# A change to a kernel

A Trainium2 kernel in raw Bass. Each change is traced through the code before it is run; then its result is given, and at the end why.

## The inputs

From the reference program:

~~~python
kernel_name = 'mk_decoder_preln_d1_seqx_r4_597c94'
~~~

The reference program's inputs, by name, type and shape:

~~~text
x: float32 [16, 256, 256]
ctx_1024: float32 [16, 256, 256]
mask_BxS2_bf0: bool [16, 256]
L0_attn_W_qk: float32 [256, 256]
L0_attn_W_v: float32 [256, 256]
L0_attn_alibi_slope: float32 [1]
L0_xattn_wq: float32 [256, 256]
L0_xattn_wk: float32 [256, 256]
L0_xattn_wv: float32 [256, 256]
L0_xattn_wfc: float32 [256, 256]
L0_ffn_w_gate: float32 [256, 8]
L0_ffn_w_gate_up: float32 [8, 256, 2048]
L0_ffn_w_down: float32 [8, 1024, 256]
~~~

## The kernel

This version passes the check below. Parts that the changes do not touch are left out, as marked.

~~~python
from contextlib import ExitStack
import numpy as np
import concourse.bass as bass
from concourse import mybir
F32 = mybir.dt.float32
F16 = mybir.dt.float16
U32 = mybir.dt.uint32
I32 = mybir.dt.int32
U8 = mybir.dt.uint8
ALU = mybir.AluOpType
ACT = mybir.ActivationFunctionType
AX = mybir.AxisListType
B, S, D = 16, 256, 256
P = 128
NT = S // P
NC = D // P
H, HD = 16, 16
HJ = H // 2
# ... lines 19 to 46 left out
WSCALE, RSCALE, ASCALE = 128.0, 32.0, 32.0
PSCALE, XSCALE = 128.0, 32.0
# ... lines 49 to 53 left out
def decoder_layer(nc, x, ctx_t_in, mask, mask_t_in, w_qk, w_v, slope, wq, wk, wv, wfc, w_gate, w_gu, w_down, out):
    with ExitStack() as stack:
        def sb(name, shape, dt=F32):
            return stack.enter_context(nc.sbuf_tensor(name, shape, dt))
        attention = ExitStack()
        def ab(name, shape, dt=F32):
            return attention.enter_context(nc.sbuf_tensor(name, shape, dt))
        def bank(name):
            return stack.enter_context(nc.psum_tensor(name, [P, 512], F32))
        def sem(name):
            return stack.enter_context(nc.semaphore(name))
        def sems(name, n=2):
            return [sem(f"{name}{i}") for i in range(n)]
# ... lines 67 to 82 left out
        wg_sb = sb("wg_sb", [P, NC, E])
        wg_split = sb("wg_split", [P, 2, NC, E], F16)
        WQK, WK, WV1, WQ, WV2, WFC = range(6)
        HI, LO = 0, 1
        x_res = sb("x_res", [P, B * NT, D])
# ... lines 88 to 93 left out
        sum1 = sb("sum1", [P, NT])
# ... lines 95 to 101 stand in the diff
        rstd3 = sb("rstd3", [P, NT])
# ... lines 103 to 198 left out
        q_lo = ab("q_lo", [P, NC, S], F16)
        k_hi = ab("k_hi", [P, NC, S], F16)
        k_lo = ab("k_lo", [P, NC, S], F16)
        w_split = ab("w_split", [P, 6, 2, NC, D], F16)
        Q_ROWS, MASK_ROW, MAX_ROW = 2 * HD, 6 * HD, 6 * HD + 1
        k_stack = ab("k_stack", [P, 2, 2, HJ, S], F16)
        q_stack = ab("q_stack", [P, 2, HJ, S], F16)
        v_aug = ab("v_aug", [P, 2, NT, H, 32])
# ... lines 207 to 215 stand in the diff
        wgu_sb, wd_sb = [], []
        for j in range(STREAMS):
            wgu_sb.append(sb(f"wgu_sb{j}", [P, 2, NC * 2 * F], F16))
            wd_sb.append(sb(f"wd_sb{j}", [P, 2, FC * D], F16))
        rows = sb("rows", [P, STREAMS, 2 * D], F16)
# ... lines 221 to 228 left out
        second = x_res[:].rearrange("p t d -> p (t d)").bitcast(F16)
# ... lines 230 to 237 left out
        s_ring = [bank(f"s_ring{i}") for i in range(2)]
        t_ring = [bank(f"t_ring{i}") for i in range(2)]
        pv = bank("pv")
        front = [bank(f"front{i}") for i in range(2)]
        tail = bank("tail")
# ... lines 243 to 247 left out
        def bank_v(n):
            return pv if isinstance(n, int) and n < 2 else front[0]
        down_banks = [s_ring[0], pv]
        consts_loaded, slope_loaded, gate_loaded = map(sem, "consts_loaded slope_loaded gate_loaded".split())
        raw_loaded = sems("raw_loaded", 6)
        pool_const = sem("pool_const")
        q_zeroed, mask_rows_set, alibi_set, alibi_masked = map(
            sem, "q_zeroed mask_rows_set alibi_set alibi_masked".split())
        w_hi = sem("w_hi")
        w_lo = sem("w_lo")
        mask_set = sem("mask_set")
        rows_set = sem("rows_set")
        x_loaded, ctx_loaded = sems("x_loaded"), sems("ctx_loaded")
        ln1_step, ln1_var, ln1_rstd, ln1_done = map(sem, "ln1_step ln1_var ln1_rstd ln1_done".split())
        ln2_step, ln2_var, ln2_rstd, ln2_done = map(sem, "ln2_step ln2_var ln2_rstd ln2_done".split())
        xnt_ps, xnt_sb, xnt_lo, q1_ps, q1_sb, v1_ps, v1_sb = map(
            sem, "xnt_ps xnt_sb xnt_lo q1_ps q1_sb v1_ps v1_sb".split())
        sc_ps, s1_step, nmax1_sb, p1_sb, rsum1_sb = map(sem, "sc_ps s1_step nmax1_sb p1_sb rsum1_sb".split())
        p1t_ps, p1t_sb, at_ps, x1_sb = map(sem, "p1t_ps p1t_sb at_ps x1_sb".split())
        xn2t_ps, xn2t_sb, xn2t_lo, ctxt_sb, ctxt_lo = map(sem, "xn2t_ps xn2t_sb xn2t_lo ctxt_sb ctxt_lo".split())
        q_ps, qhi_sb, qlo_sb, k_ps, khi_sb, klo_sb = map(sem, "q_ps qhi_sb qlo_sb k_ps khi_sb klo_sb".split())
        v2_ps, v2_sb = sem("v2_ps"), sem("v2_sb")
        k_stacked, q_stacked = sems("k_stacked"), sems("q_stacked")
        K_STACKS, Q_STACKS = 7, 4
# ... lines 272 to 278 stand in the diff
            sem, "xn3_hi xn3_lo xn3t_in gate_ps gate_step logits_sb gexp_sb".split())
        chosen_sb, rank_ps, place_step, rank_sb, entry_sb, pos_sb = map(
            sem, "chosen_sb rank_ps place_step rank_sb entry_sb pos_sb".split())
        scattered, entry_free, normed_out = sems("scattered"), sem("entry_free"), sems("normed_out")
        piece_in = sems("piece_in")
        piece_hi, piece_split, piece_out = map(sem, "piece_hi piece_split piece_out".split())
        slot_step, table_sb, fill_step = map(sem, "slot_step table_sb fill_step".split())
        entry_in, row_sb, place_sb, y_out = sems("entry_in", STREAMS), sem("row_sb"), sem("place_sb"), sem("y_out")
# ... lines 287 to 289 left out
        gu_ps, silu_sb, act_sb = map(sem, "gu_ps silu_sb act_sb".split())
        ahi_sb, alo_sb, down_ps, y0_sb, y1_sb, act_used = map(sem, "ahi_sb alo_sb down_ps y0_sb y1_sb act_used".split())
        zeroed, pads_out, stream_out, k_zeroed, ones_set = map(sem, "zeroed pads_out stream_out k_zeroed ones_set".split())
        act_passed, vec_passed, pool_passed, sp_passed = map(sem, "act_passed vec_passed pool_passed sp_passed".split())
# ... lines 294 to 309 left out
        def _(sp):
# ... lines 311 to 329 left out
            sp.dma_start(wg_sb[:], w_gate.rearrange("(c p) n -> p c n", p=P)).then_inc(gate_loaded, 16)
# ... lines 331 to 335 left out
            def store_normed(c, p):
                sp.wait_ge(xn3_lo, c + 2)
                sp.dma_start(normed[bass.ds(c * S, S)].rearrange("(t p) d -> p t d", p=P), xn3_h[:, p]
                             ).then_inc(normed_out[p], 16)
            def transpose_normed(c, p):
                sp.wait_ge(xn3_lo, c + 2)
                sp.sem_inc(sp_passed, 1)
                sp.wait_ge(gate_ps, c + 1)
# ... lines 344 to 349 stand in the diff
                for i in range(CHUNKS):
# ... lines 351 to 370 left out
            for p in range(2):
                sp.wait_ge(k_zeroed, p + 1)
                sp.dma_start(q_stack[MASK_ROW:MASK_ROW + 1, p], row_const[0:HJ, 0]).then_inc(rows_set, 16)
                for r in range(2):
                    sp.dma_start(k_stack[MAX_ROW + r:MAX_ROW + r + 1, p, r], row_const[0:HJ, 1]).then_inc(rows_set, 16)
            sp.wait_ge(mask_rows_set, 1)
            sp.dma_start(mask_rows, mask_h[:]).then_inc(rows_set, 16)
            for p in range(2):
                sp.sem_inc(normed_out[p], 16)
            sp.sem_inc(xn3t_in, 32)
            sp.wait_ge(zeroed, 1)
            sp.dma_start(normed[B * S:B * S + SLOT], xn3_h[:, 1, 0]).then_inc(pads_out, 16)
            sp.dma_start(out[B * S:B * S + SLOT], xn3_h[:, 1, 0].bitcast(F32)).then_inc(pads_out, 16)
# ... lines 384 to 411 left out
            def stack_max(s, p):
                sp.wait_ge(nmt_sb, s + 1)
# ... lines 414 to 422 left out
            def load_down(e, j, cond=None):
# ... lines 424 to 429 stand in the diff
                    load_next(b + 4, p)
# ... lines 431 to 493 left out
            def transpose_rows(j, g):
# ... lines 495 to 500 stand in the diff
            for j in range(STREAMS):
                entries_at(j, j)
            sp.wait_ge(piece_out, 16 * CHUNKS * B)
            first = expert(0)
            load_gate_up(first, 0)
# ... lines 506 to 508 left out
                entries_at(STREAMS + j, j)
# ... lines 510 to 515 stand in the diff
                if j == 2:
# ... lines 517 to 530 left out
            def slot(s, j, g, weights, ahead):
# ... lines 532 to 538 left out
                if ahead:
                    sp.wait_ge(row_sb, s + STREAMS + 1)
                    if isinstance(s, int) and s + 2 * STREAMS >= FULL:
# ... lines 542 to 547 stand in the diff
                    transpose_normed(B - 1, 1)
# ... lines 549 to 569 left out
        @block.gpsimd
# ... lines 571 to 576 stand in the diff
            def f_norm1(n, p):
# ... lines 578 to 580 left out
                pool.sem_inc(pool_passed, 1)
                for t in range(NT):
                    o = nc.gpsimd.tensor_scalar(xn[:, t], x_in[:, p, t], moments[:, 0, t, 0:1], rstd[:, 0, t:t + 1],
                                                ALU.subtract, ALU.mult)
# ... lines 585 to 635 left out
            def scatter_first(c, p, u):
                pool.wait_ge(scattered[1 - p], 64 * u + (FILL if p == 0 else 0))
                pool.sem_inc(entry_free, 1)
                pool.wait_ge(entry_sb, 2 * c + 2)
                pool.wait_ge(pos_sb, c + 1)
                pool.sem_inc(pool_passed, 1)
# ... lines 642 to 646 left out
            def rest(src, halves, ready, lo, n):
                pool.wait_ge(ready, n + 1)
                nc.gpsimd.tensor_tensor(halves[:, LO], src[:], halves[:, HI], ALU.subtract).then_inc(lo, 1)
            def xn_rest(n):
                rest(xn_t, xn_h, xnt_sb, xnt_lo, n)
            def ctx_rest(n):
                rest(ctx_t, ctx_h, ctxt_sb, ctxt_lo, n)
# ... lines 654 to 663 stand in the diff
                pool.sem_inc(pool_passed, 1)
                for c in range(0, CHUNK, LOCKED):
                    o = nc.gpsimd.tensor_tensor(w_halves[:, i, 1, c:c + LOCKED], w_scaled[:, i, c:c + LOCKED],
                                                w_halves[:, i, 0, c:c + LOCKED], ALU.subtract)
# ... lines 668 to 735 left out
            def gather(s, j, g):
# ... lines 737 to 740 left out
                pool.sem_inc(pool_passed, 1)
# ... lines 742 to 752 left out
            def scatter_results(s, j, g):
# ... lines 754 to 756 left out
                pool.sem_inc(pool_passed, 1)
# ... lines 758 to 790 left out
            for s in range(2 * STREAMS):
# ... lines 792 to 801 left out
                if s == 3:
                    xn3_rest(B - 1, 1)
                    pool.wait_ge(stream_out, 16 * B)
                    pool.wait_ge(pads_out, 32)
# ... lines 806 to 835 left out
        def _(act):
            def copy(to, frm):
                return nc.scalar.activation(to, frm, ACT.Copy)
            def as_chunks(bank_):
                return bank_[:].rearrange("p (c n) -> p c n", c=NC)
            act.wait_ge(ones_set, 1)
            for p in range(2):
                nc.scalar.activation(k_stack[:, p].rearrange("p r j q -> p (r j q)").bitcast(F32),
                                     ones[:, 0:1].to_broadcast([P, HJ * S]), ACT.Copy, scale=0.0).then_inc(k_zeroed, 1)
            def weight_hi(i):
                act.wait_ge(raw_loaded[i], 16)
                nc.scalar.activation(w_split[:, i, HI], w_raw[:, i], ACT.Copy, scale=PSCALE).then_inc(w_hi, 1)
            weight_hi(WQK)
            def f_xnt(n):
                act.wait_ge(xnt_ps, n + 1)
                nc.scalar.activation(xn_t[:], as_chunks(bank_a(n)), ACT.Copy, scale=XSCALE)
                nc.scalar.activation(xn_h[:, HI], as_chunks(bank_a(n)), ACT.Copy, scale=XSCALE).then_inc(xnt_sb, 1)
            def f_q1(n):
                act.wait_ge(q1_ps, n + 1)
                nc.scalar.activation(q1_t[:], as_chunks(bank_a(n)), ACT.Copy, scale=UNSCALE).then_inc(q1_sb, 1)
            def f_v1(n):
                act.wait_ge(v1_ps, n + 1)
                nc.scalar.activation(v1[:], as_chunks(bank_b(n)), ACT.Copy, scale=UNSCALE).then_inc(v1_sb, 1)
# ... lines 859 to 863 left out
            def f_probs_t(n):
                act.wait_ge(p1t_ps, n + 1)
                copy(p1_t[:], bank_a(n)[:, 0:3 * P].rearrange("p (b q) -> p b q", b=3)).then_inc(p1t_sb, 1)
            def f_xn2t(n):
                act.wait_ge(xn2t_ps, n + 1)
                nc.scalar.activation(xn2_t[:], as_chunks(bank_a(n)), ACT.Copy, scale=XSCALE)
                nc.scalar.activation(xn2_h[:, HI], as_chunks(bank_a(n)), ACT.Copy, scale=XSCALE).then_inc(xn2t_sb, 1)
            def f_ctxt(n, p, u):
# ... lines 872 to 875 left out
                nc.scalar.activation(ctx_h[:, HI], ctx_in[:, p], ACT.Copy, scale=XSCALE).then_inc(ctxt_sb, 1)
            def f_q(n, q, u):
# ... lines 878 to 880 left out
                nc.scalar.activation(q_hi[:], as_chunks(bank_b(n)), ACT.Copy, scale=HSCALE * UNSCALE).then_inc(qhi_sb, 1)
            def f_k(n, q, u):
# ... lines 883 to 885 left out
                nc.scalar.activation(k_hi[:], as_chunks(bank_b(n)), ACT.Copy, scale=UNSCALE).then_inc(khi_sb, 1)
            def f_v2(n, p):
# ... lines 888 to 894 stand in the diff
                nc.scalar.activation(nmax_t[:], s_ring[0][0:H, 0:S], ACT.Copy, scale=MAX_Q).then_inc(nmt_sb, 1)
            def h_exp(b, g, r):
# ... lines 897 to 899 left out
                elif r == 0 and g == 0:
                    act.wait_ge(mask_set, 1)
                act.sem_inc(act_passed, 1)
                nc.scalar.activation(probs_t[:, g % 2, r], t_ring[r][:].rearrange("p (j q) -> p j q", j=2),
                                     ACT.Exp, bias=mask_bias[:, g % 2, bass.ds(b, 1)]).then_inc(exp_sb, 1)
            def h_out(b, p, jp):
# ... lines 906 to 920 stand in the diff
            def split_hi(k, i, p, u):
                act.wait_ge(piece_in[p], 16 * CHUNKS * u)
                if isinstance(k, int) and k == 0:
                    act.wait_ge(w_lo, 2 * i + 2)
                elif i == 0:
                    act.wait_ge(piece_split, CHUNKS * k)
                    act.wait_ge(piece_out, 16 * CHUNKS * k)
                nc.scalar.activation(w_halves[:, i, 0], w_piece[:, p, i], ACT.Copy, scale=WSCALE)
                nc.scalar.activation(w_scaled[:, i], w_piece[:, p, i], ACT.Copy, scale=WSCALE).then_inc(piece_hi, 1)
# ... lines 930 to 985 left out
            def before_last():
# ... lines 987 to 1008 left out
# ... lines 1009 to 1014 stand in the diff
# ... lines 1015 to 1038 left out
                f_v2(1, 1)
# ... lines 1040 to 1048 stand in the diff
            def act_round(s, f):
# ... lines 1050 to 1055 left out
                copy(act_hi[:, f], act_t[:, f % 2]).then_inc(ahi_sb, 1)
# ... lines 1057 to 1070 left out
            def slot(s, j):
                first = isinstance(s, int) and s == 0
                for f in range(FP):
# ... lines 1074 to 1076 left out
                    nc.scalar.activation(silu_g[:, f % 2], gu_ring[f][:, 0:2 * SLOT], ACT.Silu,
                                         scale=1 / (WSCALE * RSCALE)).then_inc(silu_sb, 1)
# ... lines 1079 to 1086 left out
            act.wait_ge(nmt_sb, B)
# ... lines 1088 to 1111 left out
        def _(vec):
            def stats_of(src, st, step):
                vec.sem_inc(vec_passed, 1)
# ... lines 1115 to 1117 left out
            def aggregate(k, st, mo, step):
                vec.wait_ge(step, LN_STEPS * k + 1)
                vec.sem_inc(vec_passed, 1)
# ... lines 1121 to 1154 left out
            def f_sums(n):
                vec.wait_ge(p1_sb, n + 1)
                nc.vector.reciprocal(rsum1[:], sum1[:]).then_inc(rsum1_sb, 1)
# ... lines 1158 to 1174 left out
            def f_q(n):
                vec.wait_ge(qhi_sb, n + 1)
                nc.vector.scalar_tensor_tensor(q_lo[:], bank_b(n)[:].rearrange("p (c n) -> p c n", c=NC),
                                               HSCALE * UNSCALE, q_hi[:], ALU.mult, ALU.subtract).then_inc(qlo_sb, 1)
            def f_k(n):
                vec.wait_ge(khi_sb, n + 1)
                nc.vector.scalar_tensor_tensor(k_lo[:], bank_b(n)[:].rearrange("p (c n) -> p c n", c=NC), UNSCALE,
                                               k_hi[:], ALU.mult, ALU.subtract).then_inc(klo_sb, 1)
            def h_max(s, n0, n1):
                for n in range(n0, n1):
                    vec.wait_ge(s_ps, 16 * s + n + 1)
# ... lines 1186 to 1211 stand in the diff
                                               residual(c), ALU.mult, ALU.add).then_inc(x2_sb, 1)
# ... lines 1213 to 1217 left out
            def t_var3(c):
                vec.wait_ge(ln3_step, LN_STEPS * c + 2)
                nc.vector.tensor_scalar(var_eps3[:], moments3[:, :, 1], 1 / (RSCALE * RSCALE), EPS_LN / (RSCALE * RSCALE),
                                        ALU.mult, ALU.add).then_inc(ln3_var, 1)
# ... lines 1222 to 1226 left out
            def t_norm3(c):
                vec.wait_ge(xn3_lo, c + 1)
# ... lines 1229 to 1234 left out
            def t_shift(c):
                vec.wait_ge(gate_step, GATE_STEPS * c + 1)
                nc.vector.tensor_tensor(logits[:], gate_logits(), lmax[:].unsqueeze(2).to_broadcast([P, NT, E]),
                                        ALU.subtract).then_inc(logits_sb, 1)
# ... lines 1239 to 1244 left out
            def t_sum_recip(c):
                vec.wait_ge(gate_step, GATE_STEPS * c + 2)
                nc.vector.reciprocal(grec[:], gsum[:]).then_inc(gate_step, 1)
# ... lines 1248 to 1251 left out
            def t_top(c):
                vec.wait_ge(gate_step, GATE_STEPS * c + 4)
                vec.sem_inc(vec_passed, 1)
                for t in range(NT):
                    nc.vector.max(top_v[:, t], gprob[:, t]).then_inc(gate_step, 1)
            def t_top_index(c):
                vec.wait_ge(gate_step, GATE_STEPS * c + 6)
                vec.sem_inc(vec_passed, 1)
# ... lines 1260 to 1277 left out
            def t_den_recip(c):
                vec.wait_ge(gate_step, GATE_STEPS * c + 11)
                nc.vector.reciprocal(gdenr[:], gden1[:]).then_inc(gate_step, 1)
# ... lines 1281 to 1290 left out
            def t_rows(c, p):
                vec.wait_ge(entry_free, c + 1)
                vec.sem_inc(vec_passed, 1)
# ... lines 1294 to 1313 left out
            def t_next_row(c):
                vec.wait_ge(place_step, PLACE_STEPS * c + 1)
                nc.vector.tensor_tensor(next_row[:], next_row[:], tail[:, NT * E:(NT + 1) * E], ALU.add
                                        ).then_inc(rank_sb, 1)
# ... lines 1318 to 1330 left out
            def t_place(c, p):
# ... lines 1332 to 1334 left out
                t_pos(c)
# ... lines 1336 to 1345 stand in the diff
                if s:
# ... lines 1347 to 1425 left out
            nc.vector.memset(early_past[:], float(EARLY))
# ... lines 1427 to 1440 stand in the diff
                vec.wait_ge(w_hi, i + 1)
                nc.vector.scalar_tensor_tensor(w_split[:, i, LO], w_raw[:, i], PSCALE, w_split[:, i, HI],
                                               ALU.mult, ALU.subtract).then_inc(w_lo, 1)
            def query_zero():
                nc.vector.memset(q_stack[:], 0.0).then_inc(q_zeroed, 1)
            def masks():
                vec.wait_ge(consts_loaded, 16 * CONST_LOADS)
                nc.vector.tensor_scalar(mask_h[:], mask_u8[:], MASK_K, None, ALU.mult).then_inc(mask_rows_set, 1)
                nc.vector.tensor_scalar(mask_bias[:], mask_t8[:], MASK_BIAS, None, ALU.mult).then_inc(mask_set, 1)
            def alibi_scale():
                vec.wait_ge(slope_loaded, 16)
                vec.wait_ge(pool_const, 19)
                nc.vector.tensor_scalar(alibi[:], alibi[:], slope_sb[:, 0:1], None, ALU.mult).then_inc(alibi_set, 1)
            def fill_rows():
# ... lines 1455 to 1457 left out
                nc.vector.tensor_scalar(fill_i[:], fill_i[:], SLOT - 1, None, ALU.bitwise_and).then_inc(fill_step, 1)
# ... lines 1459 to 1464 stand in the diff
                weight_rest(0)
# ... lines 1466 to 1500 left out
                h_max(0, 7, 12)
# ... lines 1502 to 1510 stand in the diff
                step[0] += 1
                ins.then_inc(slot_step, 1)
                vec.wait_ge(slot_step, step[0])
            def count_rows(tokens):
                vec.wait_ge(rank_sb, tokens)
                then(nc.vector.tensor_tensor(count[:], next_row[0:1], region0[0:1], ALU.subtract))
# ... lines 1517 to 1622 left out
            def act_rest(s, f):
                vec.wait_ge(ahi_sb, FP * s + f + 1)
                nc.vector.tensor_tensor(act_lo[:, f], act_t[:, f % 2], act_hi[:, f], ALU.subtract).then_inc(alo_sb, 1)
            def slot_rows(s, j, g):
                vec.wait_ge(entry_in[j], 16 * g + (48 if isinstance(s, int) and s >= FULL else 16))
                vec.sem_inc(vec_passed, 1)
                nc.vector.tensor_copy(row_i[:, j:j + 1], slot_entry[:, bass.ds(s, 1), ROW]).then_inc(row_sb, 1)
            def slot_places(s, j):
                if not isinstance(s, int) or s >= STREAMS:
                    vec.wait_ge(y_out, 16 * (s - STREAMS + 1))
                vec.sem_inc(vec_passed, 1)
# ... lines 1634 to 1637 left out
            def result(s, j):
# ... lines 1639 to 1642 left out
                nc.vector.tensor_scalar(y_sb[:, j], down_banks[j % 2][:, 0:D], slot_gate[:, j:j + 1], None, ALU.mult
                                        ).then_inc(y1_sb, 1)
            def last_tail(s, f):
# ... lines 1646 to 1652 stand in the diff
                    t_norm3(B - 1)
# ... lines 1654 to 1663 left out
            def slot(s, j, g, more):
                first = isinstance(s, int) and s == 0
                for f in range(FP):
# ... lines 1667 to 1674 left out
                    if f == 2 and j % 2 == 0 and not first:
# ... lines 1676 to 1681 left out
                            slot_rows(s + STREAMS, j, g + 1)
# ... lines 1683 to 1689 stand in the diff
                h_max(b + 1, 0, 4)
# ... lines 1691 to 1697 left out
                h_max(b + 1, 12, 16)
# ... lines 1699 to 1705 stand in the diff
                t_logits(b - 1)
# ... lines 1707 to 1718 left out
        def _(pe):
            def transpose(to, frm):
                return nc.tensor.transpose(to, frm, ident[0:frm.shape[0], 0:frm.shape[0]])
            def transpose_tiles(bank_, src):
                for t in range(NT):
                    for c in range(NC):
                        o = transpose(bank_[:, c * S + t * P:c * S + (t + 1) * P], src[:, t, c * P:(c + 1) * P])
                return o
# ... lines 1727 to 1741 left out
            pe.sem_inc(gate_ps, 1)
            pe.wait_ge(pool_const, 19)
            def weights(n, w):
                if isinstance(n, int) and n == 0:
                    pe.wait_ge(w_lo, w + 1)
            def f_xnt(n):
                pe.wait_ge(ln1_done, n + 1)
                if not isinstance(n, int) or n > 1:
                    pe.wait_ge(v2_sb, n)
# ... lines 1751 to 1807 left out
            def f_v2(n):
                weights(n, WV2)
                weights(n, WFC)
                if isinstance(n, int) and n == 1:
                    pe.wait_ge(v2_sb, 1)
# ... lines 1813 to 1817 left out
            def h_scores(s, p, u, n0, n1):
                for n in range(n0, n1):
                    qt, j = n // HJ, n % HJ
                    later = not isinstance(s, int)
                    if n == 0:
                        pe.wait_ge(k_stacked[p], 16 * K_STACKS * (u + 1))
# ... lines 1824 to 1835 stand in the diff
                                             start=True, stop=True)
                    o.then_inc(s_ps, 1)
            def h_max(s):
                pe.wait_ge(smax, 16 * s + 16)
                for qt in range(NT):
                    o = transpose(s_ring[0][0:H, qt * P:(qt + 1) * P], nmax[:, qt].rearrange("p r j -> p (r j)"))
                o.then_inc(nmt_ps, 1)
            def h_scores_t(b, p, g, r):
                jp, kt = g // 2, g % 2
# ... lines 1845 to 1853 left out
            def h_values(b, p, g):
                jp, kt = g // 2, g % 2
                pe.wait_ge(exp_sb, 16 * b + 2 * g + 2)
                if g == 0:
                    pe.wait_ge(v2_sb, b + 1)
                if kt == 0 and (not isinstance(b, int) or b > 0 or jp >= 1):
                    pe.wait_ge(o_sb, 4 * b + jp)
                for r in range(2):
                    for jj in range(2):
                        q = 32 * (2 * r + jj)
                        o = nc.tensor.matmul(pv[q:q + 32, 0:S],
# ... lines 1865 to 1895 stand in the diff
                pe.wait_ge(xn3t_in, 16 * c + 48)
                products = [(r, w, k) for r, w in ((HI, HI), (LO, HI), (HI, LO)) for k in range(NC)]
                for t in range(NT):
                    for i, (r, w, k) in enumerate(products):
                        o = nc.tensor.matmul(tail[:, t * E:(t + 1) * E], xn3_t[:, t, NC * r + k], wg_split[:, w, k],
                                             start=(i == 0), stop=(i == len(products) - 1))
                o.then_inc(gate_ps, 1)
            def t_rank(c):
                pe.wait_ge(chosen_sb, c + 1)
                nc.tensor.matmul(tail[:, 0:NT * E], tri[:], chosen[:].rearrange("p t e -> p (t e)"),
                                 start=True, stop=False)
                nc.tensor.matmul(tail[:, E:2 * E], ones[:], chosen[:, 0], start=False, stop=True)
                nc.tensor.matmul(tail[:, NT * E:(NT + 1) * E], ones[:], chosen[:, 0], start=True, stop=False)
                nc.tensor.matmul(tail[:, NT * E:(NT + 1) * E], ones[:], chosen[:, 1], start=False, stop=True
# ... lines 1910 to 1921 stand in the diff
                    pe.wait_ge(max_stacked[p], 16 * h + 16)
                    h_scores_t(b, p, 0, 0)
# ... lines 1924 to 1931 stand in the diff
                    h_scores_t(b, p, 1, 0)
# ... lines 1933 to 1936 left out
                if c:
                    t_fc(b - 1)
# ... lines 1939 to 2020 left out
                if c:
# ... lines 2022 to 2033 stand in the diff
                h_scores(b + 1, q, h + p, 0, 2)
# ... lines 2035 to 2067 left out
                h_scores(b + 1, q, h + p, 14, 15)
# ... lines 2069 to 2074 stand in the diff
                f_k(0)
# ... lines 2076 to 2097 left out
                h_scores(0, 0, 0, 14, 16)
# ... lines 2099 to 2111 stand in the diff
                    pe.wait_ge(exp_sb, 16 * B - 3 + f)
                products = [(c, w, r) for c in range(NC) for w, r in ((HI, HI), (HI, LO), (LO, HI))]
# ... lines 2114 to 2132 left out
            def down(s, j, g, f):
                pe.wait_ge(alo_sb, FP * s + f + 1)
                if f == 0:
                    pe.wait_ge(wd_in[j], 16 * g + 16)
# ... lines 2137 to 2143 stand in the diff
                mixed = isinstance(s, int) and s >= FULL
# ... lines 2145 to 2155 left out
                for k in range(2):
                    for i, (a, w) in enumerate(products):
                        tile_ = 2 * f + k
                        o = nc.tensor.matmul(down_banks[j % 2][:, 0:D], a[:, f, k * SLOT:(k + 1) * SLOT],
                                             wd_sb[j][:, w, tile_ * D:(tile_ + 1) * D], start=(tile_ == 0 and i == 0),
                                             stop=(tile_ == FC - 1 and i == len(products) - 1))
                o.then_inc(down_ps if f == FP - 1 else act_used, 1)
# ... lines 2163 to 2172 stand in the diff
                if s == 4 and f == 1:
# ... lines 2174 to 2176 left out
            def slot(s, j, g):
# ... lines 2178 to 2180 left out
                for f in range(FP):
# ... lines 2182 to 2187 left out
                    elif not isinstance(s, int) or s > 0:
                        down(s - 1, (j - 1) % STREAMS, g - (0 if j else 1), FP - 2 + f)
# ... lines 2190 to 2197 stand in the diff
                    h_scores_t(b, 1, g, 0)
# ... lines 2199 to 2206 stand in the diff
                        t_fc_rest(b - 1)
# ... lines 2208 to 2226 left out
def kernel(x, ctx_1024, mask_BxS2_bf0, L0_attn_W_qk, L0_attn_W_v, L0_attn_alibi_slope, L0_xattn_wq, L0_xattn_wk,
           L0_xattn_wv, L0_xattn_wfc, L0_ffn_w_gate, L0_ffn_w_gate_up, L0_ffn_w_down):
    import concourse.bacc as bacc
# ... lines 2230 to 2238 stand in the diff
    aps = {k: nc.dram_tensor(f"in_{k}", v.shape, mybir.dt.from_np(v.dtype), kind="ExternalInput").ap()
           for k, v in given.items()}
    out = nc.dram_tensor("out", (B * S + SLOT, D), F32, kind="ExternalOutput").ap()
    decoder_layer(nc, **aps, out=out)
    r = run_bass_kernel_spmd(nc, [{f"in_{k}": v for k, v in given.items()}], core_ids=[0])
    return r.results[0]["out"][:B * S].reshape(B, S, D)
~~~

## The check

Each version is built for the chip and then run in the instruction-level simulator with its race detector on. The run must end, and the outputs must be finite and agree with the reference within bounds. A version can fail by a data race, a semaphore race, a deadlock, NaN or inf, wrong values, a read of memory that it has not written, or a refusal by the build. The simulator fills memory that was never written with NaN and refuses most reads of bytes that still belong to an earlier tile. The race detector takes semaphore waits and drains, with what follows from them, as order. Queue order serves between TensorE's matmuls and transposes, except in the row-tile case below; on another engine it does not order a compute instruction's write after an earlier compute instruction's read, whatever the distance. It also counts as data races, when nothing orders them, two engines on one PSUM bank and 32-partition quadrant, reads included; two matmuls from different row tiles of one tiling mode into one bank and quadrant; and two Pool instructions in which different Q7 cores both read or both write the same 16 partitions, the cores being counted from each operand's start partition. A wait on an engine's compute instruction covers its earlier compute instructions. Most reads of SBUF or PSUM bytes last written under another tensor's name are refused, padding included.

## Change 1, to the kernel above

~~~diff
--- before.py
+++ after.py
@@ -95,7 +95,6 @@
         rsum1 = sb("rsum1", [P, NT])
         nmax = sb("nmax", [P, NT, 2, HJ])
         nmax_t = sb("nmax_t", [H, S], F16)
-        rden = sb("rden", [P, NT, HJ // 2, 4])
         stats3 = sb("stats3", [P, NT, 6])
         moments3 = sb("moments3", [P, NT, 2])
         var_eps3 = sb("var_eps3", [P, NT])
@@ -207,9 +206,9 @@
         probs_t = ab("probs_t", [P, 2, 2, 2, S])
         o_nh = ab("o_nh", [P, 2, NC, S], F16)
         o_t = ab("o_t", [P, 2, HJ // 2, S])
-        o_n = ab("o_n", [P, NT, D])
-        o_nt = ab("o_nt", [P, NC, S])
-        xn3 = o_n
+        o_num = ab("o_num", [P, NC, S])
+        o_den = ab("o_den", [P, NC, S])
+        xn3 = o_den[:].rearrange("p c q -> p (c q)").rearrange("p (t d) -> p t d", t=NT)
         xn3_h = ab("xn3_h", [P, 2, NT, 2 * D], F16)
         xn3_t = ab("xn3_t", [P, NT, 2 * NC, P], F16)
         attention.close()
@@ -272,7 +271,7 @@
         s_ps, smax, nmt_ps, nmt_sb = map(sem, "s_ps smax nmt_ps nmt_sb".split())
         max_stacked = sems("max_stacked")
         st_ps, exp_sb, pv_ps, o_sb = map(sem, "st_ps exp_sb pv_ps o_sb".split())
-        oq_ps, on_step, on_sb, ont_ps, ont_sb, ont_lo = map(sem, "oq_ps on_step on_sb ont_ps ont_sb ont_lo".split())
+        on_in, on_step, on_sb, ont_sb, ont_lo = map(sem, "on_in on_step on_sb ont_sb ont_lo".split())
         fc_ps, x2_sb, ln3_step, ln3_var, ln3_rstd, ln3_done = map(
             sem, "fc_ps x2_sb ln3_step ln3_var ln3_rstd ln3_done".split())
         xn3_hi, xn3_lo, xn3t_in, gate_ps, gate_step, logits_sb, gexp_sb = map(
@@ -344,6 +343,17 @@
                 sp.sem_inc(sp_passed, 1)
                 sp.dma_start_transpose(xn3_t[:].rearrange("p t a n -> p (t a) n"),
                                        xn3_h[:, p].rearrange("p t d -> p (t d)")).then_inc(xn3t_in, 16)
+            def fetch_out(c, p):
+                sp.wait_ge(o_sb, 4 * c + 4)
+                sp.sem_inc(sp_passed, 1)
+                sp.wait_ge(ont_lo, c + 1)
+                sp.sem_inc(sp_passed, 1)
+                sp.dma_start(o_num[:].rearrange("p c q -> p (c q)"),
+                             o_t[0:P:2, p].rearrange("p j q -> p (j q)")).then_inc(on_in, 16)
+                sp.wait_ge(xn3_lo, c + 1)
+                sp.sem_inc(sp_passed, 1)
+                sp.dma_start(o_den[:].rearrange("p c q -> p (c q)"),
+                             o_t[1:P:2, p].rearrange("p j q -> p (j q)")).then_inc(on_in, 16)
             def load_pieces(b, k, p):
                 if not isinstance(b, int) or b >= 2:
                     sp.wait_ge(piece_hi, CHUNKS * (b - 1))
@@ -424,6 +434,8 @@
                 sp.dma_start(wd_sb[j][:], down_split[bass.ds(e, 1)].rearrange("e p a n -> p (e a) n"), cond=cond
                              ).then_inc(wd_in[j], 16)
             def iteration(b, p, h, c, t, s, f, n):
+                if c and f:
+                    fetch_out(b - 1, 1 - p)
                 if n:
                     load_pieces(b + 3, h + 1 + p, 1 - p)
                 if f and (not isinstance(b, int) or b + 4 < B):
@@ -495,6 +507,7 @@
                 sp.wait_ge(rows_in[j], 16 * g + 16)
                 sp.sem_inc(sp_passed, 1)
                 sp.dma_start_transpose(rows_t[:, j], rows[:, j]).then_inc(rows_t_in[j], 16)
+            fetch_out(B - 3, 1)
             sp.wait_ge(table_sb, 1)
             sp.wait_ge(scattered[1], 64 * (EARLY_TOKENS // 2) + 16)
             sp.wait_ge(scattered[0], 64 * (EARLY_TOKENS - EARLY_TOKENS // 2))
@@ -510,6 +523,7 @@
             sp.wait_ge(max_stacked[1], 16 * (B // 2))
             load_down(first, 0)
             sp.wait_ge(exp_sb, 16 * (B - 1))
+            fetch_out(B - 2, 0)
             transpose_rows(0, 0)
             transpose_rows(1, 0)
             for j in range(1, STREAMS):
@@ -542,6 +556,7 @@
                         half_entries_at(s + 2 * STREAMS, j)
                     else:
                         entries_at(s + 2 * STREAMS, j)
+            fetch_out(B - 1, 1)
             for s in range(2 * STREAMS):
                 if s == 2:
                     store_stream(B - 1)
@@ -571,6 +586,7 @@
         def _(pool):
             pool.sem_inc(entry_free, 1)
             pool.sem_inc(xn3_lo, 1)
+            pool.sem_inc(ont_lo, 1)
             def rsqrt_norm1(n):
                 pool.wait_ge(ln1_var, n + 1)
                 nc.gpsimd.tensor_tensor(rstd[:, 0], var_eps[:, 0], half_neg[:], ALU.pow).then_inc(ln1_rstd, 1)
@@ -654,10 +670,10 @@
             def xn2_rest(n):
                 rest(xn2_t, xn2_h, xn2t_sb, xn2t_lo, n)
             def out_rest(c):
-                rest(o_nt, o_nh, ont_sb, ont_lo, c)
+                rest(o_num, o_nh, ont_sb, ont_lo, c)
             def xn3_rest(c, p):
                 pool.wait_ge(xn3_hi, c + 1)
-                nc.gpsimd.tensor_tensor(xn3_h[:, p, :, D:2 * D], xn3[:], xn3_h[:, p, :, 0:D], ALU.subtract
+                nc.gpsimd.tensor_tensor(xn3_h[:, p, :, D:2 * D], xn3, xn3_h[:, p, :, 0:D], ALU.subtract
                                         ).then_inc(xn3_lo, 1)
             def split_lo(k, i):
                 pool.wait_ge(piece_hi, CHUNKS * k + i + 1)
@@ -888,7 +904,7 @@
                 act.wait_ge(v2_ps, n + 1)
                 if not isinstance(n, int) or n >= 2:
                     act.wait_ge(pv_ps, 8 * n - 8)
-                nc.scalar.activation(v_aug[:, p, :, :, 0:HD], bank_v(n)[:].rearrange("p (t h d) -> p t h d", t=NT, h=H),
+                nc.scalar.activation(v_aug[:, p, :, :, 0:2 * HD:2], bank_v(n)[:].rearrange("p (t h d) -> p t h d", t=NT, h=H),
                                      ACT.Copy, scale=UNSCALE).then_inc(v2_sb, 1)
             def h_max(s):
                 act.wait_ge(nmt_ps, s + 1)
@@ -906,15 +922,14 @@
                 act.wait_ge(pv_ps, 8 * b + 2 * jp + 2)
                 copy(o_t[:, p, jp], pv[:, 0:S]).then_inc(o_sb, 1)
             def t_ont(c):
-                act.wait_ge(ont_ps, c + 1)
-                nc.scalar.activation(o_nt[:], as_chunks(tail), ACT.Copy, scale=XSCALE)
-                nc.scalar.activation(o_nh[:, HI], as_chunks(tail), ACT.Copy, scale=XSCALE).then_inc(ont_sb, 1)
+                act.wait_ge(on_sb, c + 1)
+                copy(o_nh[:, HI], o_num[:]).then_inc(ont_sb, 1)
             def t_xn3(c, p, u):
                 act.wait_ge(ln3_done, c + 1)
                 act.wait_ge(normed_out[p], 16 * u + 16)
                 act.wait_ge(xn3t_in, 16 * c + 16)
                 act.sem_inc(act_passed, 1)
-                copy(xn3_h[:, p, :, 0:D], xn3[:]).then_inc(xn3_hi, 1)
+                copy(xn3_h[:, p, :, 0:D], xn3).then_inc(xn3_hi, 1)
             def t_gate(c):
                 act.wait_ge(logits_sb, c + 1)
                 nc.scalar.activation(gexp[:], logits[:], ACT.Exp, scale=1 / (RSCALE * PSCALE)).then_inc(gexp_sb, 1)
@@ -1009,6 +1024,11 @@
                 t_gate(b - 1)
                 h_out(b, p, 3)
                 h_max(b + 1)
+            def gate_hi():
+                act.wait_ge(gate_loaded, 16)
+                nc.scalar.activation(wg_split[:, HI], wg_sb[:], ACT.Copy, scale=PSCALE).then_inc(w_hi, 1)
+            def pads_ready():
+                act.wait_ge(pads_out, 32)
             def first_fronts():
                 weight_hi(1)
                 f_ctxt(0, 0, 0)
@@ -1040,9 +1060,8 @@
                 split_hi(1, 1, 1, 1)
                 split_hi(1, 2, 1, 1)
                 f_xn2t(1)
-                act.wait_ge(gate_loaded, 16)
-                nc.scalar.activation(wg_split[:, HI], wg_sb[:], ACT.Copy, scale=PSCALE).then_inc(w_hi, 1)
-                act.wait_ge(pads_out, 32)
+                gate_hi()
+                pads_ready()
                 h_max(0)
                 f_q(1, 0, 1)
             attention_loop(act, first_fronts, iteration)
@@ -1186,26 +1205,15 @@
                     nc.vector.tensor_reduce(nmax[:, n // HJ, :, n % HJ],
                                             s_ring[n % 2][:].rearrange("p (r k) -> p r k", r=2),
                                             AX.X, ALU.max, negate=True).then_inc(smax, 1)
-            def query_major(bank_):
-                return bank_[:].rearrange("p (j c w) -> p j c w", j=HJ // 2, w=32)
-            def t_recip(c, qt, bank_):
-                vec.wait_ge(oq_ps, 2 * c + qt + 1)
-                nc.vector.reciprocal(rden[:, qt], query_major(bank_)[:, :, :, HD]).then_inc(on_step, 1)
-            def t_divide(c, qt, bank_):
-                if qt == 0:
-                    vec.wait_ge(xn3_lo, c + 1)
-                vec.wait_ge(on_step, 2 * c + qt + 1)
-                for r in range(2):
-                    m = nc.vector.tensor_tensor(
-                        o_n[:, qt, r * P:(r + 1) * P].rearrange("p (j c d) -> p j c d", c=2, d=HD),
-                        query_major(bank_)[:, :, 2 * r:2 * r + 2, 0:HD],
-                        rden[:, qt, :, 2 * r:2 * r + 2].unsqueeze(3).to_broadcast([P, HJ // 2, 2, HD]), ALU.mult)
-                m.then_inc(on_sb, 1)
-            def t_norm(c, first, second):
-                t_recip(c, 0, first)
-                t_recip(c, 1, second)
-                t_divide(c, 0, first)
-                t_divide(c, 1, second)
+            def t_recip(c):
+                vec.wait_ge(on_in, 32 * c + 32)
+                nc.vector.reciprocal(o_den[:], o_den[:]).then_inc(on_step, 1)
+            def t_divide(c):
+                vec.wait_ge(on_step, c + 1)
+                nc.vector.scalar_tensor_tensor(o_num[:], o_num[:], XSCALE, o_den[:], ALU.mult, ALU.mult).then_inc(on_sb, 1)
+            def t_norm(c):
+                t_recip(c)
+                t_divide(c)
             def t_add(c):
                 vec.wait_ge(fc_ps, c + 1)
                 nc.vector.scalar_tensor_tensor(residual(c), tail[:].rearrange("p (t d) -> p t d", t=NT), UNSCALE,
@@ -1336,10 +1344,8 @@
                 t_pos_i(c, p)
             def iteration(b, p, h, c, t, s, f, n):
                 if c:
-                    t_recip(b - 1, 0, s_ring[0])
-                    t_recip(b - 1, 1, s_ring[1])
-                    t_divide(b - 1, 0, s_ring[0])
-                    t_divide(b - 1, 1, s_ring[1])
+                    t_recip(b - 1)
+                    t_divide(b - 1)
                 if n:
                     f_stats1(b + 3, 1 - p, h + 1 + p)
                     f_aggr1(b + 3)
@@ -1427,14 +1433,12 @@
             nc.vector.memset(early_used[:], 0.0)
             nc.vector.memset(odd_row[:], float(DUMMY))
             nc.vector.memset(xn3_h[:, 1, 0], 0.0).then_inc(zeroed, 1)
-            nc.vector.memset(v_aug[:, 0], 0.0).then_inc(slot_step, 1)
+            nc.vector.memset(v_aug[:, 0], 1.0)
             f_stats1(0, 0, 0)
             f_aggr1(0)
             f_var1(0)
             def value_ones():
-                nc.vector.memset(v_aug[:, 1], 0.0).then_inc(slot_step, 1)
-                vec.wait_ge(slot_step, 2)
-                nc.vector.memset(v_aug[:, :, :, :, HD:HD + 1], 1.0)
+                nc.vector.memset(v_aug[:, 1], 1.0)
             def first_norm():
                 normalise(x_in[:, 0], xn, 0, moments[:, 0], rstd[:, 0], ln1_rstd, ln1_done)
             def weight_rest(i):
@@ -1459,6 +1463,10 @@
                 vec.wait_ge(fill_step, 2)
                 nc.vector.tensor_scalar(fill[:, :, ROW], fill_i[:], float(B * S), None, ALU.add
                                         ).then_inc(fill_step, 1)
+            def gate_lo():
+                vec.wait_ge(w_hi, 7)
+                nc.vector.scalar_tensor_tensor(wg_split[:, LO], wg_sb[:], PSCALE, wg_split[:, HI], ALU.mult,
+                                               ALU.subtract).then_inc(w_lo, 1)
             def first_fronts():
                 value_ones()
                 first_norm()
@@ -1502,9 +1510,7 @@
                 f_norm2(1)
                 h_max(0, 12, 16)
                 f_q(1)
-                vec.wait_ge(w_hi, 7)
-                nc.vector.scalar_tensor_tensor(wg_split[:, LO], wg_sb[:], PSCALE, wg_split[:, HI], ALU.mult, ALU.subtract
-                                               ).then_inc(w_lo, 1)
+                gate_lo()
             attention_loop(vec, first_fronts, iteration)
             step = [2]
             def then(ins):
@@ -1646,7 +1652,7 @@
                 if s == 0 and f == 2:
                     t_place(B - 2, 0)
                 if s == 1 and f == 0:
-                    t_norm(B - 1, tail, pv)
+                    t_norm(B - 1)
                 if s == 2 and f == 2:
                     t_stream(B - 1)
                 if s == 2 and f == 3:
@@ -1683,7 +1689,7 @@
                 act_rest(s, FP - 1)
             def last_maxima():
                 b = B - 2
-                t_norm(b - 1, tail, s_ring[1])
+                t_norm(b - 1)
                 early_table(0)
                 early_table(1)
                 early_table(2)
@@ -1699,7 +1705,7 @@
                 t_choose(b - 1, 1)
             def last_attention():
                 b = B - 1
-                t_norm(b - 1, front[0], s_ring[1])
+                t_norm(b - 1)
                 t_place(b - 2, 1)
                 t_stream(b - 1)
                 t_norm3(b - 1)
@@ -1824,12 +1830,8 @@
                         pe.wait_ge(q_stacked[p], 16 * Q_STACKS * (u + 1))
                     if n >= 2:
                         pe.wait_ge(smax, 16 * s + n - 1)
-                    elif n == 0 and (later or 1 < s < B - 1):
-                        pe.wait_ge(on_sb, 2 * s - 3)
-                    elif n == 0 and s > 0:
+                    elif n == 0 and (later or s > 0):
                         pe.wait_ge(nmt_sb, s)
-                    elif n == 1 and (later or s > 1):
-                        pe.wait_ge(on_sb, 2 * s - 2)
                     for r in range(2):
                         o = nc.tensor.matmul(s_ring[n % 2][:, r * S:(r + 1) * S],
                                              q_stack[:, p, j, qt * P:(qt + 1) * P], k_stack[:, p, r, j],
@@ -1865,31 +1867,13 @@
                                              v_aug[:, p, kt, HJ * r + 2 * jp + jj],
                                              probs_t[:, g % 2, r, jj], start=(kt == 0), stop=(kt == 1))
                 o.then_inc(pv_ps, 1)
-            def t_half(c, p, qt, bank_):
-                pe.wait_ge(o_sb, 4 * c + 4)
-                if not isinstance(c, int) or c < B - 3:
-                    if qt == 0:
-                        pe.wait_ge(nmt_sb, c + 2)
-                elif c == B - 2:
-                    pe.wait_ge(v2_sb, B)
-                elif c > 0:
-                    pe.wait_ge(rank_sb, c)
-                for jp in range(HJ // 2):
-                    o = transpose(bank_[:, jp * P:(jp + 1) * P], o_t[:, p, jp, qt * P:(qt + 1) * P])
-                o.then_inc(oq_ps, 1)
-            def t_queries(c, p, second):
-                t_half(c, p, 0, tail)
-                t_half(c, p, 1, second)
-            def t_ont(c):
+            def t_fc(c):
                 if not isinstance(c, int) or c > 0:
                     pe.wait_ge(rank_sb, c)
-                pe.wait_ge(on_sb, 2 * c + 2)
-                transpose_tiles(tail, o_n).then_inc(ont_ps, 1)
-            def t_fc(c):
                 pe.wait_ge(ont_sb, c + 1)
                 project(tail, o_nh, WFC, 0, OF_HI, start=True)
             def t_fc_rest(c):
-                pe.wait_ge(ont_lo, c + 1)
+                pe.wait_ge(ont_lo, c + 2)
                 project(tail, o_nh, WFC, 0, OF_LO, stop=True)
                 project(tail, o_nh, WFC, 1, OF_HI + OF_LO, start=True, stop=True).then_inc(fc_ps, 1)
             def t_gate(c):
@@ -1910,12 +1894,8 @@
                                  ).then_inc(rank_ps, 1)
             def iteration(b, p, h, c, t, s, f, n):
                 q = 1 - p
-                if c:
-                    t_half(b - 1, q, 0, s_ring[0])
                 if f:
                     f_xnt(b + 2)
-                if c:
-                    t_half(b - 1, q, 1, s_ring[1])
                 if f:
                     f_k(b + 2)
                 if t:
@@ -1924,8 +1904,6 @@
                     h_scores_t(b, p, 0, 1)
                 if f:
                     f_q1(b + 2)
-                if c:
-                    t_ont(b - 1)
                 if f:
                     f_k_rest(b + 2)
                 if t:
@@ -2022,12 +2000,9 @@
                     t_rank(b - 1)
             def before_last():
                 b, p, q, h = B - 2, 0, 1, B // 2 - 1
-                t_half(b - 1, q, 0, tail)
-                t_half(b - 1, q, 1, s_ring[1])
                 pe.wait_ge(max_stacked[p], 16 * h + 16)
                 h_scores_t(b, p, 0, 0)
                 h_scores_t(b, p, 0, 1)
-                t_ont(b - 1)
                 h_scores_t(b, p, 1, 0)
                 t_fc(b - 1)
                 h_scores_t(b, p, 1, 1)
@@ -2069,6 +2044,8 @@
                 h_values(b, p, 7)
                 h_scores(b + 1, q, h + p, 15, 16)
                 h_max(b + 1)
+            def gate_ready():
+                pe.wait_ge(w_lo, 7)
             def first_fronts():
                 f_xnt(0)
                 f_q1(0)
@@ -2099,13 +2076,13 @@
                 f_q(1)
                 h_max(0)
                 f_q_rest(1)
-                pe.wait_ge(w_lo, 7)
+                gate_ready()
             attention_loop(pe, first_fronts, iteration)
             def gate_up(s, j, f):
                 if not isinstance(s, int) or s > 0:
                     pe.wait_ge(act_sb, FP * (s - 1) + f + 1)
                 elif f == 0:
-                    pe.wait_ge(on_sb, 2 * B - 2)
+                    pe.wait_ge(v2_sb, B)
                 elif f == 1:
                     pe.wait_ge(qlo_sb, B)
                 else:
@@ -2137,7 +2114,7 @@
                     if isinstance(s, int) and s == 0:
                         pe.wait_ge(nmt_sb, B)
                     elif isinstance(s, int) and s == 1:
-                        pe.wait_ge(on_sb, 2 * B)
+                        pe.wait_ge(o_sb, 4 * B)
                     else:
                         pe.wait_ge((y0_sb, y1_sb)[j % 2], 2 * g + j // 2)
                 products = ((act_hi, HI), (act_lo, HI), (act_hi, LO))
@@ -2163,10 +2140,6 @@
             def last_tail(s, f):
                 if s == 0 and f == 1:
                     t_rank(B - 2)
-                if s == 0 and f == 3:
-                    t_queries(B - 1, 1, pv)
-                if s == 1 and f == 1:
-                    t_ont(B - 1)
                 if s == 2 and f == 1:
                     t_fc(B - 1)
                     t_fc_rest(B - 1)
@@ -2190,8 +2163,6 @@
             before_last()
             def last_attention():
                 b = B - 1
-                t_half(b - 1, 0, 0, front[0])
-                t_half(b - 1, 0, 1, s_ring[1])
                 t_rank(b - 2)
                 pe.wait_ge(max_stacked[1], 16 * (B // 2))
                 for g in range(HJ):
@@ -2199,8 +2170,6 @@
                     h_scores_t(b, 1, g, 1)
                     if g > 0:
                         h_values(b, 1, g - 1)
-                    if g == 1:
-                        t_ont(b - 1)
                     if g == 2:
                         t_fc(b - 1)
                     if g == 3:
@@ -2230,9 +2199,11 @@
     from concourse.bass_utils import run_bass_kernel_spmd
     def by_head(w):
         return w.T.reshape(D, 2, HJ // 2, 2, HD).transpose(0, 3, 1, 4, 2).reshape(D, D)
+    def by_pair(w):
+        return w.T.reshape(2, 2, 2, 2, HD, D).transpose(2, 0, 3, 4, 1, 5).reshape(D, D)
     given = {"x": x, "ctx_t_in": np.swapaxes(ctx_1024, 1, 2), "mask": mask_BxS2_bf0, "mask_t_in": mask_BxS2_bf0.T,
              "w_qk": L0_attn_W_qk, "w_v": L0_attn_W_v.T, "slope": L0_attn_alibi_slope, "wq": by_head(L0_xattn_wq),
-             "wk": by_head(L0_xattn_wk), "wv": L0_xattn_wv.T, "wfc": L0_xattn_wfc.T, "w_gate": L0_ffn_w_gate,
+             "wk": by_head(L0_xattn_wk), "wv": L0_xattn_wv.T, "wfc": by_pair(L0_xattn_wfc), "w_gate": L0_ffn_w_gate,
              "w_gu": L0_ffn_w_gate_up, "w_down": L0_ffn_w_down}
     given = {k: np.ascontiguousarray(v) for k, v in given.items()}
     nc = bacc.Bacc("TRN2", target_bir_lowering=False, num_devices=1)
~~~

### Trace

1. Diff, in order.
- SBUF: `rden`, `o_n` and `o_nt` go; `o_num` and `o_den` [P, NC, S] come; `xn3` becomes a view of `o_den`.
- Semaphores: `oq_ps` and `ont_ps` go; `on_in` comes.
- SP: `fetch_out(c, p)` is added, with calls in the loop and for B-3, B-2 and B-1.
- Pool: an initial `ont_lo` increment; `out_rest` reads `o_num`; `xn3_rest` reads the view.
- ACT: `f_v2` writes even columns of `v_aug`; `t_ont` copies `o_num`; gate helpers are split out.
- Vector: `t_recip`/`t_divide` work on SBUF. The `v_aug` memsets are now 1.0 and lose two `slot_step` increments and one wait. `gate_lo` is split out.
- PE: `t_half`, `t_queries` and `t_ont` go; waits change in `h_scores`, `t_fc`, `t_fc_rest`, `gate_up` and `down`.
- Host: `by_pair` reorders wfc.

2. Does the layout match the new weight order? `h_values` puts head 8r+2jp+jj at PSUM rows q=32(2r+jj). `v_aug` now holds value d in column 2d and 1.0 in column 2d+1, so row q+2d is a numerator and q+2d+1 the denominator. `o_t[0:P:2, p]` is 64 rows of 4*256=1024 elements, and the destination is 128 rows of 512. Source row k=16(2r+jj)+d fills destination rows 2k (jp 0,1) and 2k+1 (jp 2,3). With jp=2a+c, the partition is 64r+32jj+2d+a and the chunk is c. `by_pair` splits features as (r, a, c, jj, d) and transposes to (c, r, jj, d, a), whose row is 128c+64r+32jj+2d+a. The two agree for every r, a, c, jj and d.

3. Are the differing DMA shapes [128,512] and [64,1024] acceptable? Both hold 65536 fp32 elements. Both keep the partition in dim 0; the source steps two rows there and no later dim crosses partitions, as the Trainium skill's DMA rules ask. The kernel already copies `row_const[0:HJ, 0]` into a one-partition slice of `q_stack`, so differing shapes are met elsewhere. No fault is printed.

4. Is the scale kept? `t_divide` forms `o_num * XSCALE * o_den` after the reciprocal. `t_ont` copies that to the fp16 half and `out_rest` subtracts the half. `UNSCALE` in the projection still fits. The operands are SBUF, full partitions, fp32: legal for Vector.

5. `fetch_out` order. For c=0, `o_sb` >= 4, `ont_lo` >= 1 (Pool's initial increment), `xn3_lo` >= 1 (initial). For c=7, `ont_lo` >= 8 means `out_rest(6)` is done. It waited on `ont_sb` 7, so ACT's read of `o_num` is also done. `xn3_lo` >= 8 means `xn3_rest(6)` is done; that follows `xn3_hi`, so ACT's read of the `o_den` view is closed. For c=15 the counts are 16 in both. `t_recip(c)` waits for 32c+32, the full total of both DMAs. The next pair cannot start before `ont_lo` moves past that wait, so the shared semaphore is not filled early.

6. Who protects `o_t[:, p]` when b writes it again after b-2? ACT's `t_ont(b-2)` waits `on_sb` b-1, which follows the Vector wait on `on_in`; it runs in trip b-1, ahead of `h_out(b)` on ACT. The DMA reads are therefore complete. `t_norm3(c)` overwrites `o_den` only after `fc_ps`, which needs `ont_sb`, hence `on_sb`: `t_divide`'s read is closed.

7. Do the fetches cover all trips? In the loop, c and f give b=1..13, so 0..12. The explicit calls give 13, 14, 15. Complete.

8. PE waits. `s_ring[0]` is last read by ACT for `nmt_sb`, which n==0 waits for. `s_ring[1]` was last read by the maxima, and PE's `h_max(s-1)` waited `smax` 16s. The removed transposes were the other users. `t_fc` takes over `rank_sb` c for `tail`. `t_fc_rest` uses c+2, matching the initial `ont_lo` increment. `gate_up` round 0 waits `v2_sb` B for `front[0]`; `down` at s=1 waits `o_sb` 4B for `pv`. Nothing printed contradicts these.

9. Are the new `v_aug` memsets ordered before ACT's writes? The memsets precede `first_norm` on Vector, whose `ln1_done` is what PE's `f_xnt(0)` waits for. A wait on an engine's compute instruction covers its earlier compute instructions, and `v2_ps` descends from it. All columns are written 1.0 first, so odd columns are defined.

10. The removed increments: which waits go with them? Formerly `nc.vector.memset(v_aug[:, 0], 0.0).then_inc(slot_step, 1)` made 1 and the memset in `value_ones` made 2, checked by `vec.wait_ge(slot_step, 2)`. After the loop stands, unchanged, `step = [2]`. Then `then(ins)` does `step[0] += 1`, `ins.then_inc(slot_step, 1)`, `vec.wait_ge(slot_step, step[0])`.

11. By hand after the change: `slot_step` is 0 after the fronts. The first `then` sets step to 3, raises the semaphore to 1 and waits for 3. Vector stops there, and later `then` calls lie behind that wait. Could another increment supply the missing 2? The base 2 equals exactly the two removed increments, and the diff adds none. An unseen extra one would have left the old exact count wrong. The other changed helpers raise other semaphores, such as `w_lo`, `w_hi` and `on_step`, not `slot_step`.

12. Is `then` reached? `count_rows` calls it. Its caller is in left-out lines, but the routing table after the loop (`early_table(0)` in `last_maxima`) is the natural user, and SP waits on `table_sb`. With Vector stuck, SP, Pool and the expert stage never proceed.

13. Weighing: layout, scales, buffer reuse and DMA counts hold. The stale base `step = [2]` leaves a wait for 3 on a semaphore that reaches only 1, on every schedule. No earlier race was found in the attention loop. The forecast is a hang on Vector when the table is first built.

Verdict before the run: it deadlocks (chance of passing: 6 in 100).

### Result

The version deadlocked.

~~~text
DeadlockException: Deadlock detected!
simulate(): machine quiescent with 54 timeline(s) still parked — deadlock:
  core 0 I-10217: parked on SemWait { wait: SyncWait { sync_type: semaphore, id: 164, ant_name: Some("smax"), wait_mode: sem_ge_imm, wait_value: Some(241), wait_reg: None }, receive_overhead_ns: 29 }
  core 0 I-3960: parked on SemWait { wait: SyncWait { sync_type: semaphore, id: 181, ant_name: Some("ln3_var"), wait_mode: sem_ge_imm, wait_value: Some(14), wait_reg: None }, receive_overhead_ns: 35 }
~~~

## Trying a fix

Steps 10 and 11 found this fault. PE's parked `smax` wait of 241 is 16 * 15 + 1, and `ln3_var` stops short of 14: both need Vector work likely queued behind `early_table(0)` in `last_maxima`. `step` must start at the new `slot_step` count, 0.

~~~diff
--- before.py
+++ after.py
@@ -1513,5 +1513,5 @@
                 gate_lo()
             attention_loop(vec, first_fronts, iteration)
-            step = [2]
+            step = [0]
             def then(ins):
                 step[0] += 1
~~~

The first `then` now raises `slot_step` to 1 and waits for 1, and each later call stays equal. Earlier Vector memsets are still covered by the later chains through `ln1_rstd`. The risks are a left-out wait on an absolute `slot_step` count, or a second fault in the last fetches, where `fetch_out(B - 2, 0)` needs `xn3_lo` 15 and `fetch_out(B - 1, 1)` needs 16. The printed order supports both, so a pass is likely. Chance of passing: 84 in 100.

The patched version passed the check.

The run confirms that a base of 0 ends the hang, and the forecast held; the patched version was not run on a chip. The stop at `early_table(0)` stays an inference, since that body is left out. The patch cures the fault: each `then` now waits for exactly the increments made. It adds no order and gives up no part of the change. Putting an increment back on each of the two `v_aug` memsets is another place to mend.

## Why change 1 failed

The deciding rule comes from the code: a constant base must equal the increments made before it. Until the change, the two increments on the zeroing memsets of `v_aug` supplied that base, so the first `then(...)` met its wait. A chip executes the same wait. The Trainium skill's page on debugging hangs lists an unsatisfiable semaphore wait as a cause of hangs, so it would hang there too (not run).

The trace in hindsight. The forecast was right, and for the real cause. Steps 10 and 11 decided it, and they hold. Step 12 rested on left-out lines for the caller of `count_rows`; the result supports it, since both printed waits are owed by Vector. Step 6 also leaned on unprinted order in ACT's loop. The patched version keeps the new layout, `by_pair`, the `fetch_out` waits and the memsets without the `slot_step` wait, and it passes, which settles for the checker the doubts of steps 2 to 9. The trace named no second fault, and the run showed none.

To carry over. When a change removes an instruction that carries `.then_inc`, or only its increment, list every later wait on that semaphore, including those whose threshold comes from a Python counter with a fixed base such as `step = [2]`, and recount the first one.
